# A change to a kernel

A Trainium2 kernel in raw Bass. Each change is traced through the code before it is run; then its result is given, and at the end why.

## The inputs

From the reference program:

~~~python
kernel_name = 'mk_cond_resid_d4_seqx_r4_e90b1c'
~~~

The reference program's inputs, by name, type and shape:

~~~text
x: float32 [128, 64, 1024]
itok_B_8_3872: int32 [128]
itok_B_0_15: int32 [128]
itok_B_6_15: int32 [128]
itok_B_0_2: int32 [128]
L0_cond_log_dt: float32 [64]
L0_cond_C: float32 [64, 64, 2]
L0_cond_log_A_real: float32 [64, 64]
L0_cond_A_imag: float32 [64, 64]
L0_cond_D: float32 [64]
L1_cond_weights: float32 [16, 64, 64]
L2_cond_base_weight: float32 [1024, 1024]
L2_cond_base_bias: float32 [1024]
L2_cond_lora_A_w: float32 [32, 16, 1024]
L2_cond_lora_B_w: float32 [32, 1024, 16]
L3_cond_W: float32 [1024, 1024]
L3_cond_lora_A: float32 [5, 1024, 32]
L3_cond_lora_B_w: float32 [1024, 32]
~~~

## The kernel

This version passes the check below. Parts that the changes do not touch are left out, as marked.

~~~python
import math
import concourse.bass as bass
from concourse import mybir
F32, F32R = mybir.dt.float32, mybir.dt.float32r
I32, U8 = mybir.dt.int32, mybir.dt.uint8
ALU = mybir.AluOpType
ACT = mybir.ActivationFunctionType
B, C, T = 128, 64, 1024
N = 64
P = 128
K8 = T // P
S1 = 16
A2N, R2 = 32, 16
L3N, R3 = 5, 32
AR, LR = A2N * R2, L3N * R3
G = 32
HB = T // 2
TILES = B // 2
KR = 2 * R2 + 2 * R3
# ... lines 20 to 24 left out
QT = T // 4
FOLD = 3 * QT
TOEP = 3 * QT
TFOLD = FOLD - P
LAYOUT_END = 229368
def program(nc, x, steps, cond, adapter, labeler, log_dt, ssm_c, log_a_real, a_imag, ssm_d,
            mix_w, w2, bias2, lora2_a, lora2_b, w3, lora3_a, lora3_b, out):
    base = (nc.sbuf_base + 63) // 64 * 64
    def at(name, shape, dtype, offset):
        size = math.prod(shape[1:]) * mybir.dt.size(dtype)
        assert base + offset + size <= LAYOUT_END, (name, base + offset + size)
        return nc.alloc_sbuf_tensor_at(name, shape, dtype, offset=base + offset), (offset + size + 31) // 32 * 32
    half_t = K8 // 2
    dense0, o_dense1 = at("dense0", [P, 2, half_t, T], F32R, 0)
    dense1, o_lora2 = at("dense1", [P, 2, half_t, T], F32R, o_dense1)
    lora2_in, o = at("lora2_in", [P, K8, AR], F32, o_lora2)
    lora3_in, o = at("lora3_in", [P, K8, LR], F32, o)
    mix, o_b3t = at("mix", [P, S1, C], F32, o)
    b3t, o_bias = at("b3t", [P, T], F32, o_b3t)
    bias_row, o = at("bias_row", [1, T], F32, o_bias)
    kern_rows, _ = at("kern_rows", [C, T], F32, o_b3t)
    fold_rows, _ = at("fold_rows", [C, FOLD], F32, o_bias)
    ident, o = at("ident", [P, P], F32, o)
    index, o = at("index", [1, 3 * B], I32, o)
    mask, o_phase = at("mask", [P, T], U8, o)
# ... lines 50 to 57 stand in the diff
    assert o <= o_lora2
    waste, _ = at("waste", [P, T], F32, o_lora2 + 4 * K8 * AR)
    b2raw, o = at("b2raw", [P, K8, AR], F32, o_lora2)
    p2, o_p3 = at("p2", [P, K8, T], F32, o_phase)
    p3, o_st = at("p3", [P, 2, K8, T], F32R, o_p3)
    staged, o = [], o_st
    for i in range(2):
        t, o = at(f"staged{i}", [P, 2, K8, P], F32R, o)
        staged.append(t)
# ... lines 67 to 74 stand in the diff
    bias_col, o = at("bias_col", [P, K8], F32, o)
    bias_p3, o = at("bias_p3", [P, K8], F32, o)
    lora_a_raw, o = at("lora_a_raw", [P, AR // P, T], F32, o_phase)
    b2_out, o = at("b2_out", [P, 2, T], F32R, o)
    c_out = []
    for i in range(AR // P + 1):
        t, o = at(f"c_out{i}", [P, LR], F32, o)
        c_out.append(t)
    hmask, o = at("hmask", [KR, P], F32, o)
    hc, hm, hs = [], [], []
    for name, two, shape, dtype in (("hc", hc, [KC, P], F32), ("hm", hm, [KR, P], F32), ("hs", hs, [KR + 1, 2, P], F32R)):
        for i in range(2):
            t, o = at(f"{name}{i}", shape, dtype, o)
            two.append(t)
    assert o <= o_p3
    stack, o_stacks = [], o_phase
# ... lines 91 to 97 stand in the diff
        return t
    logs, exps = nat("logs", N + 1), nat("exps", N + 1)
    e_k, e_f, e_q, e_2k = (nat(f"e_{n}", N + 1) for n in "kfqs")
    e_i = nat("e_i", N + 1, I32)
    aim, cri = nat("aim", N), nat("cri", 2 * N)
    decay, angle, em1, turns, frac, sin1, sinh, cosm1, zr, zi, den, nr, ni, tmp, tmp2 = (
        nat(f"n_{n}", N) for n in range(15))
    par = nat("par", 4 * 2 * N)
# ... lines 106 to 122 stand in the diff
    assert o <= o_staged_end
    o = o_p3
    def pair(name, shape, dtype=F32):
        nonlocal o
        two = []
        for i in range(2):
            t, o = at(f"{name}{i}", shape, dtype, o)
            two.append(t)
        return two
    x1_in = pair("x1_in", [P, T])
# ... lines 133 to 138 left out
    ps = [nc.alloc_psum_tensor(f"ps{i}", [P, T], F32) for i in range(4)]
    kern_d = nc.dram_tensor("kern_d", [C, T + P], F32).ap()
    fold_d = nc.dram_tensor("fold_d", [C, FOLD], F32).ap()
    x1_d = nc.dram_tensor("x1_d", [B, C, T], F32).ap()
    b2_d = nc.dram_tensor("b2_d", [A2N, R2, 2, T], F32).ap()
    c_d = nc.dram_tensor("c_d", [AR + 1, LR], F32).ap()
# ... lines 145 to 161 stand in the diff
    sem = nc.alloc_semaphore
    in_small, in_later, in_bias, in_la, in_b2, in_a3, in_b3, in_mix = (
        sem(f"in_{n}") for n in ("small", "later", "bias", "la", "b2", "a3", "b3", "mix"))
    in_w3 = [sem(f"in_w3_{i}") for i in range(K8)]
    in_w2 = [sem(f"in_w2_{i}") for i in range(K8)]
    consts = sem("consts")
    chain = sem("chain")
# ... lines 169 to 174 stand in the diff
    w3_ready, p2_ready, mix_ready = sem("w3_ready"), sem("p2_ready"), sem("mix_ready")
    job_done, job_hi = sem("job_done"), sem("job_hi")
    job_free = sem("job_free")
    staged_hi, staged_lo = sem("staged_hi"), sem("staged_lo")
    kern_ready, kern_stored = sem("kern_ready"), sem("kern_stored")
# ... lines 180 to 182 left out
    bias_ready = sem("bias_ready")
    b2_hi, b2_stored = sem("b2_hi"), sem("b2_stored")
    c_stored = sem("c_stored")
    def ready(eng, semaphore, value):
        if not isinstance(value, int) or value > 0:
            eng.wait_ge(semaphore, value)
    x_in = [sem(f"x_in{i}") for i in range(4)]
    x1_stored = [sem(f"x1_stored{i}") for i in range(4)]
    toep_in = [sem(f"toep_in{i}") for i in range(2)]
# ... lines 192 to 197 stand in the diff
    GROUPS = C // 4
    def over_channels(eng, body):
        for u in range(4):
            body(0, u)
        with eng.Fori(1, GROUPS) as k:
            for u in range(4):
                body(k, u)
    toep_view = bass.AP(tensor=kern_d.tensor, offset=T - TOEP, ap=[[T + P, C], [1, P], [1, TOEP]])
# ... lines 206 to 212 stand in the diff
            for to, of in ((logs[:, 0:N], log_a_real), (logs[:, N:N + 1], log_dt.unsqueeze(1)), (aim[:], a_imag)):
                sp.dma_start(to, of).then_inc(in_small, 16)
            for i in range(K8):
                cols = slice(i * P, (i + 1) * P)
                sp.dma_start(w3_raw[:, :, cols], w3.rearrange("(c p) d -> p c d", p=P)[:, :, cols]).then_inc(in_w3[i], 16)
                if i == 0:
                    sp.wait_ge(consts, 7)
                    sp.dma_start(kern_d[:, T:T + P], zero[:]).then_inc(kern_stored, 16)
            for i in range(K8):
                cols = slice(i * P, (i + 1) * P)
                sp.dma_start(p2[:, :, cols], w2.rearrange("(c p) t -> p c t", p=P)[:, :, cols]).then_inc(in_w2[i], 16)
            sp.dma_start(b3t[:], bias2.unsqueeze(0).to_broadcast([P, T])).then_inc(in_bias, 16)
            for half in range(2):
                sp.dma_start(mix[C * half:C * half + C], mix_w.rearrange("s c d -> c s d")).then_inc(in_mix, 16)
# ... lines 227 to 235 left out
            sp.dma_start(kern_d[:, 0:T].rearrange("h (q r) -> q h r", q=G), kern[:]).then_inc(kern_stored, 16)
            sp.wait_ge(kern_stored, 32)
            sp.wait_ge(bias_ready, 1)
            sp.dma_start(kern_rows[:], kern_d[:, 0:T]).then_inc(kern_back, 16)
            sp.wait_ge(fold_ready, 1)
            sp.dma_start(fold_d, fold_rows[:]).then_inc(fold_stored, 16)
# ... lines 242 to 253 stand in the diff
                sp.dma_start(xt[u][:], x[:, bass.ds(4 * k + u, 1), :].squeeze(1)).then_inc(x_in[u], 16)
            def load_toep(k, u):
                h = 4 * k + u
                ready(sp, toep_hi, h - 1)
                ready(sp, toep_lo, h - 1)
                sp.dma_start(toep_raw[u % 2][:, 0:TFOLD], fold_view[bass.ds(h, 1), :, :].squeeze(0)).then_inc(toep_in[u % 2], 16)
                sp.dma_start(toep_raw[u % 2][:, TFOLD:], toep_view[bass.ds(h, 1), :, :].squeeze(0)).then_inc(toep_in[u % 2], 16)
            def store_x1(k, u):
# ... lines 262 to 269 stand in the diff
                if loads or u < 1:
                    load_toep(k + (u + 3) // 4, (u + 3) % 4)
                    load_x(k + (u + 3) // 4, (u + 3) % 4)
                store_x1(k, u)
# ... lines 274 to 286 left out
            sp.wait_ge(b2_stored, 16 * (AR // P))
            sp.wait_ge(c_stored, 16 * (AR // P + 1))
        @block.gpsimd
        def _(pool):
            made = [0]
            def const(ins):
                made[0] += 1
                ins.then_inc(consts, 1)
# ... lines 295 to 306 left out
            for half, turns3 in enumerate(((0.25, 0.5, 0.25), (0.5, 0.75, 0.0))):
                for j, turn in enumerate(turns3):
                    const(nc.gpsimd.memset(phase[64 * half:64 * half + 64, j:j + 1], turn))
                    const(nc.gpsimd.memset(phase[64 * half:64 * half + 64, 3 + j:4 + j], turn * TWO_PI))
            const(nc.gpsimd.iota(ramp[:], pattern=[[1, T]], base=0, channel_multiplier=0,
                                 allow_small_or_imprecise_dtypes=True))
            assert made[0] == CONSTS
            steps_done = [0]
            def link(ins):
                steps_done[0] += 1
# ... lines 317 to 359 stand in the diff
                stage_low(n)
            def toep_low(k, u):
                h = 4 * k + u
                pool.wait_ge(toep_hi, h + 1)
                nc.gpsimd.tensor_tensor(toep[u % 2][:, 1], toep_raw[u % 2][:, ::-1], f(toep[u % 2][:, 0]),
                                        ALU.subtract).then_inc(toep_lo, 1)
            over_channels(pool, toep_low)
        @block.scalar
        def _(act):
            def trig(to, scale, bias):
                nc.scalar.activation(to, to, ACT.Sin, scale=scale, bias=bias).then_inc(fac_sin, 1)
            for to, of in ((cri[:], ssm_c.rearrange("h n c -> h (n c)")), (lens_i[:], steps.unsqueeze(1)),
# ... lines 372 to 375 left out
                act.dma_start(to, of).then_inc(in_later, 16)
            def high(j, to, of):
                act.wait_ge(job_done, j + 1)
                nc.scalar.activation(to, of, ACT.Copy).then_inc(job_hi, 1)
            def stage_high(n):
                if n < K8:
                    act.wait_ge(p2_ready, n + 1)
                elif n == K8:
                    act.wait_ge(in_b2, 16 * K8)
                if n >= 2:
                    act.wait_ge(job_done, STAGE_JOBS[n - 2] + 1)
                nc.scalar.activation(staged[n % 2][:, 0], STAGES[n], ACT.Copy).then_inc(staged_hi, 1)
            for i in range(K8):
                high(J_W3 + i, p3[:, 0, i, :], ps[(J_W3 + i) % 4][:])
                if i == 0:
# ... lines 391 to 414 stand in the diff
                stage_high(half_t + i + 2)
                high(J_D1 + i, dense1[:, 0, i, :], ps[(J_D1 + i) % 4][:])
            for m in range(AR // P):
                act.wait_ge(job_done, J_B2 + m + 1)
                if m >= 1:
                    act.wait_ge(b2_stored, 16 * m)
                nc.scalar.activation(b2_out[:, 0], ps[(J_B2 + m) % 4][:], ACT.Copy).then_inc(b2_hi, 1)
                if m + K8 + 2 < len(STAGES):
                    stage_high(m + K8 + 2)
            def split_high(k, u):
# ... lines 425 to 437 stand in the diff
            count = [0]
            def link(ins):
                count[0] += 1
                ins.then_inc(chain, 1)
                dve.wait_ge(chain, count[0])
            tt, ts, stt = nc.vector.tensor_tensor, nc.vector.tensor_scalar, nc.vector.scalar_tensor_tensor
            highs = [0]
            def low(j, to, of, high):
                highs[0] += 1
                dve.wait_ge(job_hi, highs[0])
                tt(to, of, f(high), ALU.subtract).then_inc(job_free, 1)
            def p3_low(i):
                low(J_W3 + i, p3[:, 1, i, :], ps[(J_W3 + i) % 4][:], p3[:, 0, i, :])
# ... lines 451 to 463 left out
            link(tt(e_q[:], e_q[:], e_2k[:], ALU.mult))
            link(tt(exps[:], e_q[:], e_2k[:], ALU.add))
            ar, step_time = exps[:, 0:N], exps[:, N:N + 1]
            link(ts(decay[:], ar, step_time, -1.0, ALU.mult, ALU.mult))
            link(ts(angle[:], aim[:], step_time, None, ALU.mult))
            link(ts(turns[:], angle[:], 1.0 / (2 * math.pi), None, ALU.mult))
            link(ts(tmp[:], turns[:], ROUND, ROUND, ALU.add, ALU.subtract))
# ... lines 471 to 488 stand in the diff
            link(nc.vector.reciprocal(den[:], den[:]))
            link(tt(nr[:], zi[:], aim[:], ALU.mult))
            link(tt(tmp[:], zr[:], ar, ALU.mult))
            link(tt(nr[:], nr[:], tmp[:], ALU.subtract))
            link(stt(nr[:], nr[:], 2.0, den[:], ALU.mult, ALU.mult))
            link(tt(ni[:], zr[:], aim[:], ALU.mult))
# ... lines 495 to 502 stand in the diff
            def both(j):
                return p4[:, j, :, :]
            def twice(t):
                return t[:].unsqueeze(1).to_broadcast([C, 2, N])
            link(nc.vector.tensor_copy(both(0), twice(decay)))
            link(nc.vector.tensor_copy(both(1), twice(turns)))
            link(tt(tmp[:], nr[:], c3[:, :, 0], ALU.mult))
            link(tt(tmp2[:], ni[:], c3[:, :, 1], ALU.mult))
            link(tt(both(2), twice(tmp), twice(tmp2), ALU.subtract))
            link(tt(tmp[:], nr[:], c3[:, :, 1], ALU.mult))
            link(tt(tmp2[:], ni[:], c3[:, :, 0], ALU.mult))
            link(tt(both(3), twice(tmp), twice(tmp2), ALU.add))
            nc.vector.tensor_copy(lens[:], lens_i[:]).then_inc(base_ready, 1)
            dve.wait_ge(base_ready, 1)
# ... lines 517 to 527 stand in the diff
            dve.wait_ge(in_bias, 16)
            dve.wait_ge(w3_ready, K8)
            for c in range(K8):
                link(nc.vector.tensor_tensor_reduce(out=waste[:], in0=w3_raw[:, c, :], in1=b3t[:], scale=1.0, scalar=0.0,
                                                    op0=ALU.mult, op1=ALU.add, accum_out=bias_p3[:, c:c + 1]))
                if c == 2:
                    dve.wait_ge(fac_turns, 1)
# ... lines 535 to 545 stand in the diff
                    return nc.vector.tensor_copy(to, of)
                return ts(to, of, scale, None, ALU.mult)
            for i in range(K8):
                copied(J_A3 + i, lora3_in[:, i, :], ps[(J_A3 + i) % 4][:, 0:LR]).then_inc(job_free, 1)
            for i in range(2):
                j = J_K + i
# ... lines 552 to 558 stand in the diff
                low(J_D1 + i, dense1[:, 1, i, :], ps[(J_D1 + i) % 4][:], dense1[:, 0, i, :])
            dve.wait_ge(kern_back, 16)
            tt(fold_rows[:], kern_rows[:, 0:FOLD], kern_rows[:, QT:T], ALU.add).then_inc(fold_ready, 1)
            for m in range(AR // P + 1):
                rows = P if m < AR // P else 1
                copied(J_C + m, c_out[m][0:rows], ps[(J_C + m) % 4][0:rows, 0:LR]).then_inc(job_free, 1)
            dve.wait_ge(fold_stored, 16)
            copied(J_ROW, bias_row[:], ps[J_ROW % 4][0:1, :]).then_inc(job_free, 1)
            copied(J_B3, b3t[:], ps[J_B3 % 4][:], 0.5).then_inc(job_free, 1)
            made = [0]
            def fix(ins):
                made[0] += 1
                ins.then_inc(fixed, 1)
# ... lines 572 to 576 left out
            fix(nc.vector.tensor_reduce(hm[0][0:2 * R2, 0:1], ident[0:2 * R2, R2:2 * R2], mybir.AxisListType.X, ALU.add))
            fix(nc.vector.tensor_copy(hmask[0:2 * R2, C:P], hm[0][0:2 * R2, 0:1].to_broadcast([2 * R2, C])))
            for v in range(2):
                for b in range(2):
                    fix(nc.vector.tensor_copy(hc[v][2 * R2:KC, b * C:(b + 1) * C],
                                              ident[2 * R2:KC, 2 * R2 + b:2 * R2 + b + 1].to_broadcast([2, C])))
                fix(nc.vector.memset(f(hs[v][KR:KR + 1, 0]), 1.0))
                fix(nc.vector.memset(f(hs[v][KR:KR + 1, 1]), 0.0))
# ... lines 585 to 599 stand in the diff
                h = 4 * k + u
                y, shared = ps[2 + u % 2], ps[1][:, (u % 2) * HB:(u % 2) * HB + QT]
                dve.wait_ge(conv_done, h + 1)
                ready(dve, unfold_done, h)
                nc.vector.tensor_copy(shared_in[:], shared).then_inc(shared_out, 1)
                dve.wait_ge(chain, mask_made)
                nc.vector.copy_predicated(xt[u][:, 0:HB], mask[:, 0:HB], y[:, 0:HB])
                dve.wait_ge(shared_out, h + 1)
                ready(dve, x1_ready, h)
                tt(unfolded[:, 0:QT], y[:, HB:HB + QT], shared_in[:], ALU.add)
                tt(unfolded[:, QT:HB], y[:, HB + QT:T], shared_in[:], ALU.subtract).then_inc(unfold_done, 1)
                dve.wait_ge(unfold_done, h + 1)
                dve.sem_inc(mask_begun, 1)
                nc.vector.copy_predicated(xt[u][:, HB:T], mask[:, HB:T], unfolded[:]).then_inc(x1_ready, 1)
            def channel(k, u, ahead=True):
# ... lines 615 to 621 stand in the diff
                for u in range(4):
                    channel(k, u)
            dve.wait_ge(b2_stored, 16 * (AR // P))
            constant = ((slice(2 * R2, 2 * R2 + R3), b3t[2 * R2:2 * R2 + R3]),
                        (slice(2 * R2 + R3, KR), b3t[2 * R2 + R3:KR]), (slice(KR, KR + 1), bias_row[:]))
            for u in range(4):
                channel(GROUPS - 1, u, ahead=u < 3)
                if u < 3:
                    rows, of = constant[u]
                    fix(nc.vector.tensor_copy(stack[0][rows, 0], of))
                    fix(tt(stack[0][rows, 1], of, f(stack[0][rows, 0]), ALU.subtract))
            assert made[0] == FIXED
        @block.tensor
        def _(pe):
# ... lines 636 to 643 stand in the diff
                    ins = mm(out_ap, lhs(i), rhs(i), start=i == 0, stop=i == K8 - 1)
                return ins
            for i in range(K8):
                t = job(J_W3 + i)
                pe.wait_ge(w3_ready, i + 1)
# ... lines 649 to 660 stand in the diff
                stages[0] += 1
                t = job(j)
                pe.wait_ge(staged_lo, n + 1)
                for half in range(2):
                    cols = slice(half * HB, (half + 1) * HB)
                    for c in range(K8):
                        for a, b in PASSES:
# ... lines 668 to 676 stand in the diff
                t = job(J_A3 + i)
                over_chunks(t[:, 0:LR], lambda c: p2[:, c, i * P:(i + 1) * P], lambda c: a3raw[:, c, :]).then_inc(job_done, 1)
            pe.wait_ge(factors, 1)
            for q in range(2):
                t = job(J_K + q)
                for h in range(C // 2):
                    c = q * C // 2 + h
                    ins = mm(t[0:G, h * G:(h + 1) * G], fac_u[:, c, :], fac_v[:, c, :], start=True, stop=True)
                ins.then_inc(job_done, 1)
# ... lines 686 to 688 left out
            for m in range(AR // P):
                t = job(J_C + m)
                over_chunks(t[:, 0:LR], lambda c: b2raw[:, c, m * P:(m + 1) * P], lambda c: a3raw[:, c, :]).then_inc(job_done, 1)
            t = job(J_C + AR // P)
            over_chunks(t[0:1, 0:LR], lambda c: bias_col[:, c:c + 1], lambda c: a3raw[:, c, :]).then_inc(job_done, 1)
            t = job(J_ROW)
            pe.wait_ge(bias_ready, 1)
            for c in range(K8):
                ins = mm(t[0:1, c * P:(c + 1) * P], bias_p3[:, c:c + 1], ident[:], start=True, stop=True)
            ins.then_inc(job_done, 1)
            t = job(J_B3)
            pe.wait_ge(in_b3, 16 * 4)
            for c in range(K8):
                ins = nc.tensor.transpose(t[:, c * P:(c + 1) * P], b3rep[:, c, :, :].rearrange("p a r -> p (a r)"), ident[:])
# ... lines 703 to 714 stand in the diff
                ready(pe, ut_lo, h)
                ready(pe, diff_ready, h)
                for i in range(K8):
                    ins = nc.tensor.transpose(ps[0][:, i * P:(i + 1) * P], xt[u][:, i * P:(i + 1) * P], ident[:])
                ins.then_inc(ut_ps, 1)
            def convolve(k, u):
# ... lines 721 to 726 stand in the diff
                for i in range(2):
                    for a, b in PASSES:
                        at_col = HB - i * P
# ... lines 730 to 739 stand in the diff
                    for a, b in PASSES:
# ... lines 741 to 748 stand in the diff
                convolve(k, u)
            for u in range(4):
                channel(0, u)
# ... lines 752 to 760 left out
    x2_ps, x2_copied, x2_hi, x2_lo = (sem(f"x2_{n}") for n in ("ps", "copied", "hi", "lo"))
# ... lines 762 to 781 left out
    with nc.Block() as block:
        @block.sync
        def _(sp):
# ... lines 785 to 789 left out
            def load_stack(k, v):
# ... lines 791 to 793 left out
                for b in range(2):
# ... lines 795 to 800 left out
                    sp.dma_start(c_gath[v][2 * R2 + b:2 * R2 + b + 1, cols], c_d[AR:AR + 1, bass.ds(l * R3, R3)]).then_inc(c_landed[v], 16)
# ... lines 802 to 819 left out
        def _(pool):
# ... lines 821 to 826 left out
            def gather(k, v):
# ... lines 828 to 830 left out
                for b in range(2):
                    s = pool.value_load(index[0:1, bass.ds(2 * n + b, 1)], min_val=0, max_val=S1 - 1)
                    rows = slice(b * C, (b + 1) * C)
                    ins = nc.gpsimd.tensor_copy(m_gath[v][rows, b * C:(b + 1) * C], mix[rows, bass.ds(s, 1), :].squeeze(1))
                ins.then_inc(gathered_m, 1)
                pool.wait_ge(gathered_m, n + 1)
                ready(pool, h2_ps, n - 1)
                for b in range(2):
# ... lines 839 to 842 left out
                    ins = nc.gpsimd.tensor_copy(a_gath[v][:, :, c:c + R3], lora3_in[:, :, bass.ds(l * R3, R3)])
                ins.then_inc(gathered_a, 1)
# ... lines 845 to 852 left out
        def _(act):
            def x2_high(k, v):
# ... lines 855 to 858 left out
                nc.scalar.activation(x2t[v][:, 0], x2f[v][:], ACT.Copy).then_inc(x2_hi, 1)
            def tile(k, v):
# ... lines 861 to 866 left out
                nc.scalar.activation(y_out[v][:, 0:HB], ps[2 + v][:, 0:HB], ACT.Copy).then_inc(y_left, 1)
# ... lines 868 to 870 left out
        def _(dve):
            tt = nc.vector.tensor_tensor
            def x2_copy(k, v):
# ... lines 874 to 877 left out
                nc.vector.tensor_copy(x2f[v][:], ps[0][:].rearrange("p (i m) -> p i m", i=K8)).then_inc(x2_copied, 1)
                dve.wait_ge(x2_hi, n + 1)
                tt(x2t[v][:, 1], x2f[v][:], f(x2t[v][:, 0]), ALU.subtract).then_inc(x2_lo, 1)
            def adapter_inputs(k, v):
# ... lines 882 to 884 left out
                low = ps[1][0:KR, v * HB:v * HB + P]
                tt(hm[v][:], low, hmask[:], ALU.mult).then_inc(h_sum, 1)
                tt(hc[v][0:2 * R2], low[0:2 * R2], hmask[0:2 * R2], ALU.mult).then_inc(h2_ready, 1)
            def low_rank(k, v):
# ... lines 889 to 892 left out
                tt(hm[v][:], hm[v][:], ps[1][0:KR, v * HB + P:v * HB + 2 * P], ALU.add).then_inc(h_sum, 1)
# ... lines 894 to 896 left out
                tt(hs[v][0:KR, 1], hm[v][:], f(hs[v][0:KR, 0]), ALU.subtract).then_inc(h_lo, 1)
            def tile(k, v):
# ... lines 899 to 906 left out
                nc.vector.tensor_copy(y_out[v][:, HB:T], ps[2 + v][:, HB:T]).then_inc(y_right, 1)
# ... lines 908 to 910 left out
        def _(pe):
            mm = nc.tensor.matmul
            PASSES = ((0, 0), (0, 1), (1, 0))
            def mixing(k, v):
# ... lines 915 to 919 left out
                for i in range(K8):
                    ins = mm(ps[0][:, i * P:(i + 1) * P], x1_in[v][:, i * P:(i + 1) * P], m_gath[v][:], start=True, stop=True)
                ins.then_inc(x2_ps, 1)
            def low_rank(k, v):
# ... lines 924 to 927 left out
                for i in range(K8):
                    ins = mm(ps[1][0:KR, v * HB:v * HB + P], a_gath[v][:, i, :], x2f[v][:, i, :],
                             start=i == 0, stop=i == K8 - 1)
                ins.then_inc(h2_ps, 1)
            def adapters(k, v):
                pe.wait_ge(c_landed[v], 64 * k + 64)
                pe.wait_ge(h2_ready, 2 * k + v + 1)
                mm(ps[1][0:KR, v * HB + P:v * HB + 2 * P], c_gath[v][:], hc[v][:], start=True, stop=True).then_inc(h_ps, 1)
            def dense(k, v):
# ... lines 937 to 953 left out
                for a in range(2):
                    for b in range(2 - a):
                        for half in range(2):
                            cols = slice(half * HB, (half + 1) * HB)
                            ins = mm(y[:, cols], hs[v][:, a, :], stack[v][:, b, cols], start=False, stop=a == 1)
                ins.then_inc(y_ps, 1)
# ... lines 960 to 969 left out
def kernel(**inputs):
# ... lines 971 to 975 left out
    for name in _INS:
        a = np.ascontiguousarray(inputs[name])
        arrays[f"in_{name}"] = a
        args.append(nc.dram_tensor(f"in_{name}", a.shape, mybir.dt.from_np(a.dtype), kind="ExternalInput").ap())
    args.append(nc.dram_tensor("out_0", (B, C, T), F32, kind="ExternalOutput").ap())
# ... lines 981 to 983 left out
~~~

## The check

Each version is built for the chip and then run in the instruction-level simulator with its race detector on. The run must end, and the outputs must be finite and agree with the reference within bounds. A version can fail by a data race, a semaphore race, a deadlock, NaN or inf, wrong values, a read of memory that it has not written, or a refusal by the build. The simulator fills memory that was never written with NaN and refuses most reads of bytes that still belong to an earlier tile.

## Change 1, to the kernel above

~~~diff
--- before.py
+++ after.py
@@ -50,8 +50,8 @@
     w3_raw, o = at("w3_raw", [P, K8, T], F32, 0)
     assert o <= o_dense1
     fac_u, o = at("fac_u", [P, C, G], F32, o_dense1)
-    fac_v, o = at("fac_v", [P, C, G], F32, o)
-    fac_w, o_fac_t = at("fac_w", [P, C, G], F32, o)
+    fac_v, o_fac_w = at("fac_v", [P, C, G], F32, o)
+    fac_w, o_fac_t = at("fac_w", [P, C, G], F32, o_fac_w)
     fac_t, o = at("fac_t", [P, C, G], F32, o_fac_t)
     kern, _ = at("kern", [G, C, G], F32, o_fac_t)
     ramp, _ = at("ramp", [P, T], F32, o_fac_t)
@@ -67,8 +67,8 @@
     o_staged_end = o
     a3raw, o = at("a3raw", [P, K8, LR], F32, o)
     b3rep, o = at("b3rep", [P, K8, 4, R3], F32, o)
-    part, o = at("part", [P, 4, C], F32, o)
-    grid, o = at("grid", [P, 2, G], F32, o)
+    part, o_grid = at("part", [P, 4, C], F32, o)
+    grid, o = at("grid", [P, 2, G], F32, o_grid)
     phase, o = at("phase", [P, 6], F32, o)
     last, o = at("last", [G, 1], F32, o)
     dcol, o = at("dcol", [G, C], F32, o)
@@ -91,7 +91,7 @@
     for i in range(2):
         t, o_stacks = at(f"stack{i}", [KR + 1, 2, T], F32R, o_stacks)
         stack.append(t)
-    o = o_st
+    o = o_dense1
     def nat(name, cols, dtype=F32, parts=C):
         nonlocal o
         t, o = at(name, [parts, cols], dtype, o)
@@ -106,17 +106,23 @@
     lens_i, lens = nat("lens_i", 1, I32, P), nat("lens", 1, parts=P)
     bias8 = nat("bias8", P, parts=K8)
     zero = nat("zero", P)
-    assert o <= o_staged_end, o - o_staged_end
-    ut, dt, toep, toep_raw, xt = [], [], [], [], []
+    assert o <= o_fac_w
+    toep_raw0, o = at("toep_raw0", [P, TOEP + TFOLD], F32, o_staged_end)
+    xt0, o = at("xt0", [P, T], F32, o)
+    assert o <= o_grid
+    toep_raw, xt = [toep_raw0], [xt0]
+    ut, dt, toep, utf, tri = [], [], [], [], []
     o = o_p3
-    for names, two, shape, dtype in (("ut", ut, [P, 2, K8, P], F32R), ("dt", dt, [P, 2, 2, P], F32R),
-                                     ("toep", toep, [P, 2, TOEP + TFOLD], F32R),
-                                     ("toep_raw", toep_raw, [P, TOEP + TFOLD], F32),
-                                     ("xt", xt, [P, T], F32), ("xt_", xt, [P, T], F32)):
-        for i in range(2):
-            t, o = at(f"{names}{i}", shape, dtype, o)
-            two.append(t)
-    quarter1, o = at("quarter1", [P, 2, P], F32, o)
+    for name, to, count, shape, dtype in (
+            ("ut", ut, 2, [P, 2, K8, P], F32R),
+            ("dt", dt, 2, [P, 2, 2, P], F32R),
+            ("utf", utf, 2, [P, 3, P], F32),
+            ("toep", toep, 2, [P, 2, TOEP + TFOLD], F32R),
+            ("tri", tri, 2, [P, P], F32),
+            ("toep_raw", toep_raw, 1, [P, TOEP + TFOLD], F32), ("xt", xt, 3, [P, T], F32)):
+        for i in range(count):
+            t, o = at(f"{name}_{i}", shape, dtype, o)
+            to.append(t)
     udiff, o = at("udiff", [P, 2, P], F32, o)
     shared_in, o = at("shared_in", [P, QT], F32, o)
     unfolded, o = at("unfolded", [P, HB], F32, o)
@@ -145,17 +151,20 @@
     def f(ap):
         return ap.bitcast(F32)
     J_W3 = 0
-    J_PAR = J_W3 + K8
-    J_D0 = J_PAR + 1
-    J_A3 = J_D0 + half_t
+    J_PAR = J_W3 + K8 + 1
+    J_D0 = (J_PAR - 1, J_PAR + 1, J_PAR + 2, J_PAR + 3)
+    J_A3 = J_D0[-1] + 1
     J_K = J_A3 + K8
     J_D1 = J_K + 2
     J_C = J_D1 + half_t
     J_ROW = J_C + AR // P + 1
     J_B3 = J_ROW + 1
     J_B2 = J_B3 + 1
-    J_LA = J_B2 + AR // P
-    JOBS = J_LA + K8
+    JOBS = J_B2 + AR // P
+    LA_PS = (2, 3, 1)
+    LA_ACT, LA_VECTOR = (3, 5, 7), (0, 1, 2, 4, 6)
+    def freed(j):
+        return j + 1 if j < J_PAR else j
     SMALL, LATER = 3, 7
     CONSTS = 7 + 12 + 1
     FIXED = 6 + 2 * 4 + 6
@@ -169,6 +178,9 @@
     pchain = sem("pchain")
     base_ready = sem("base_ready")
     trig_in, trig_out = sem("trig_in"), sem("trig_out")
+    part_ready = sem("part_ready")
+    fac_sum, fac_mid = sem("fac_sum"), sem("fac_mid")
+    la_done, la_vector, la_scalar = sem("la_done"), sem("la_vector"), sem("la_scalar")
     fac_turns, fac_decay = sem("fac_turns"), sem("fac_decay")
     fac_arg, fac_sin, fac_exp = sem("fac_arg"), sem("fac_sin"), sem("fac_exp")
     factors = sem("factors")
@@ -192,6 +204,7 @@
     toep_hi, toep_lo = sem("toep_hi"), sem("toep_lo")
     ut_ps, ut_hi, ut_lo = sem("ut_ps"), sem("ut_hi"), sem("ut_lo")
     diff_ready, dt_hi, dt_lo = sem("diff_ready"), sem("dt_hi"), sem("dt_lo")
+    tri_ready, utf_ready = sem("tri_ready"), sem("utf_ready")
     shared_out, unfold_done = sem("shared_out"), sem("unfold_done")
     conv_done, x1_ready = sem("conv_done"), sem("x1_ready")
     mask_begun = sem("mask_begun")
@@ -206,7 +219,7 @@
     fold_view = bass.AP(tensor=fold_d.tensor, offset=0, ap=[[FOLD, C], [1, P], [1, TFOLD]])
     b2_rows = b2_d.rearrange("a r h t -> (a r) h t")
     STAGES = [p2[:, :, i * P:(i + 1) * P] for i in range(K8)] + [b2raw[:, :, i * P:(i + 1) * P] for i in range(AR // P)]
-    STAGE_JOBS = list(range(J_D0, J_D0 + half_t)) + list(range(J_D1, J_D1 + half_t)) + list(range(J_B2, J_B2 + AR // P))
+    STAGE_JOBS = list(J_D0) + list(range(J_D1, J_D1 + half_t)) + list(range(J_B2, J_B2 + AR // P))
     with nc.Block() as block:
         @block.sync
         def _(sp):
@@ -242,12 +255,9 @@
             sp.wait_ge(job_done, J_C)
             sp.dma_start(lora_a_raw[:], lora2_a.rearrange("(c a) r t -> (a r) c t", c=AR // P)).then_inc(in_la, 16)
             for m in range(AR // P + 1):
-                sp.wait_ge(job_free, J_C + m + 1)
+                sp.wait_ge(job_free, freed(J_C + m))
                 rows = P if m < AR // P else 1
                 sp.dma_start(c_d[m * P:m * P + rows], c_out[m][0:rows]).then_inc(c_stored, 16)
-            for m in range(AR // P):
-                sp.wait_ge(job_free, J_B2 + m + 1)
-                sp.dma_start(b2_rows[m * P:(m + 1) * P], f(b2_out[:])).then_inc(b2_stored, 16)
             def load_x(k, u):
                 if not isinstance(k, int) or k > 0:
                     sp.wait_ge(x1_stored[u], 16 * k)
@@ -262,8 +272,14 @@
                 sp.wait_ge(x1_ready, 4 * k + u + 1)
                 sp.dma_start(x1_d[:, bass.ds(4 * k + u, 1), :].squeeze(1), xt[u][:]).then_inc(x1_stored[u], 16)
             sp.wait_ge(fold_stored, 16)
-            sp.wait_ge(job_done, J_LA)
-            for u in range(3):
+            sp.wait_ge(job_done, J_B3 + 1)
+            load_x(0, 0)
+            load_toep(0, 0)
+            for m in range(AR // P):
+                sp.wait_ge(job_free, freed(J_B2 + m))
+                sp.dma_start(b2_rows[m * P:(m + 1) * P], f(b2_out[:])).then_inc(b2_stored, 16)
+            sp.wait_ge(job_done, JOBS)
+            for u in range(1, 3):
                 load_x(0, u)
                 load_toep(0, u)
             def channel(k, u, loads=True):
@@ -317,43 +333,40 @@
                 ins.then_inc(pchain, 1)
                 pool.wait_ge(pchain, steps_done[0])
             tt = nc.gpsimd.tensor_tensor
+            def stage_low(n):
+                pool.wait_ge(staged_hi, n + 1)
+                tt(staged[n % 2][:, 1], STAGES[n], f(staged[n % 2][:, 0]), ALU.subtract).then_inc(staged_lo, 1)
             for weights, landed, added in ((w3_raw, in_w3, w3_ready), (p2, in_w2, p2_ready)):
                 for i in range(K8):
                     block_of = weights[:, i, i * P:(i + 1) * P]
                     pool.wait_ge(landed[i], 16)
                     tt(block_of, block_of, ident[:], ALU.add).then_inc(added, 1)
+                    if weights is p2 and i in (1, 3):
+                        stage_low(i // 2)
             def across(j):
                 return part[:, j, :].unsqueeze(2).to_broadcast([P, C, G])
             def steps_of(j):
                 return grid[:, j, :].unsqueeze(1).to_broadcast([P, C, G])
-            def stage_low(n):
-                pool.wait_ge(staged_hi, n + 1)
-                tt(staged[n % 2][:, 1], STAGES[n], f(staged[n % 2][:, 0]), ALU.subtract).then_inc(staged_lo, 1)
-            pool.wait_ge(job_free, J_PAR + 1)
-            stage_low(0)
+            pool.wait_ge(part_ready, 1)
+            pool.wait_ge(kern_stored, 16)
             tt(fac_v[:], across(1), steps_of(0), ALU.mult).then_inc(fac_turns, 1)
+            stage_low(2)
             tt(fac_t[:], across(0), steps_of(0), ALU.mult).then_inc(fac_decay, 1)
-            stage_low(1)
             pool.wait_ge(fac_exp, 1)
             pool.wait_ge(fac_sin, 1)
             link(tt(fac_u[:], fac_u[:], fac_t[:], ALU.mult))
-            link(tt(fac_u[:], fac_u[:], across(2), ALU.mult))
-            pool.wait_ge(fac_sin, 2)
-            link(tt(fac_w[:], fac_w[:], fac_t[:], ALU.mult))
-            stage_low(2)
-            link(tt(fac_w[:], fac_w[:], across(3), ALU.mult))
-            link(tt(fac_u[:], fac_u[:], fac_w[:], ALU.add))
-            link(tt(fac_v[:], across(1), steps_of(1), ALU.mult))
-            tt(fac_t[:], across(0), steps_of(1), ALU.mult).then_inc(fac_turns, 1)
+            tt(fac_u[:], fac_u[:], across(2), ALU.mult).then_inc(fac_sum, 1)
+            pool.wait_ge(fac_arg, 2)
+            tt(fac_v[:], across(1), steps_of(1), ALU.mult).then_inc(fac_turns, 1)
             stage_low(3)
-            pool.wait_ge(fac_exp, 2)
-            pool.wait_ge(fac_sin, 3)
-            tt(fac_v[:], fac_w[:], fac_t[:], ALU.mult).then_inc(factors, 1)
+            pool.wait_ge(fac_mid, 1)
+            tt(fac_t[:], across(0), steps_of(1), ALU.mult).then_inc(fac_decay, 1)
             pool.wait_ge(in_mix, 32)
-            pool.wait_ge(factors, 1)
+            pool.wait_ge(fac_decay, 2)
             for half in range(2):
                 rows = slice(C * half, C * half + C)
                 link(tt(mix[rows], mix[rows], ident[rows, C * half:C * half + C].unsqueeze(1).to_broadcast([C, S1, C]), ALU.add))
+            pool.wait_ge(pchain, steps_done[0])
             for n in range(4, len(STAGES)):
                 if n == K8:
                     pool.wait_ge(in_b2, 16 * K8)
@@ -391,24 +404,25 @@
                     act.wait_ge(trig_in, 1)
                     nc.scalar.activation(sin1[:], frac[:], ACT.Sin, scale=TWO_PI).then_inc(trig_out, 1)
                     nc.scalar.activation(sinh[:], frac[:], ACT.Sin, scale=TWO_PI / 2).then_inc(trig_out, 1)
-            act.wait_ge(job_free, J_PAR + 1)
-            act.wait_ge(kern_stored, 16)
             stage_high(0)
             stage_high(1)
+            stage_high(2)
             act.wait_ge(fac_decay, 1)
             nc.scalar.activation(fac_t[:], fac_t[:], ACT.Exp).then_inc(fac_exp, 1)
             act.wait_ge(fac_arg, 1)
             trig(fac_u[:], -TWO_PI, phase[:, 3:4])
             act.wait_ge(fac_arg, 2)
             trig(fac_w[:], -TWO_PI, phase[:, 4:5])
+            stage_high(3)
+            act.wait_ge(bias_ready, 1)
             for i in range(half_t):
-                stage_high(i + 2)
-                if i == 0:
-                    act.wait_ge(bias_ready, 1)
-                high(J_D0 + i, dense0[:, 0, i, :], ps[(J_D0 + i) % 4][:])
+                high(J_D0[i], dense0[:, 0, i, :], ps[J_D0[i] % 4][:])
+                if i in (0, 2):
+                    stage_high(4 + i // 2)
                 if i == 1:
                     act.wait_ge(fac_arg, 3)
                     trig(fac_w[:], -TWO_PI, phase[:, 5:6])
+                    act.wait_ge(fac_decay, 2)
                     nc.scalar.activation(fac_t[:], fac_t[:], ACT.Exp).then_inc(fac_exp, 1)
             act.wait_ge(kern_stored, 32)
             for i in range(half_t):
@@ -425,13 +439,20 @@
                 h = 4 * k + u
                 act.wait_ge(toep_in[u % 2], 64 * k + 32 * (u // 2) + 32)
                 ready(act, conv_done, h - 1)
+                nc.scalar.activation(tri[u % 2][:], toep_raw[u % 2][:, :TOEP + TFOLD - P - 1:-1], ACT.Copy).then_inc(tri_ready, 1)
                 nc.scalar.activation(toep[u % 2][:, 0], toep_raw[u % 2][:, ::-1], ACT.Copy).then_inc(toep_hi, 1)
                 act.wait_ge(ut_ps, h + 1)
-                nc.scalar.activation(quarter1[:], ps[0][:, QT:2 * QT].rearrange("p (i b) -> p i b", i=2), ACT.Copy)
-                nc.scalar.activation(ut[u % 2][:, 0], ps[0][:].rearrange("p (i b) -> p i b", i=K8),
-                                     ACT.Copy).then_inc(ut_hi, 1)
+                xp = ps[0][:].rearrange("p (i b) -> p i b", i=K8)
+                nc.scalar.activation(utf[u % 2][:, 0:2], xp[:, 2:4], ACT.Copy)
+                nc.scalar.activation(ut[u % 2][:, 0], xp, ACT.Copy).then_inc(ut_hi, 1)
+                nc.scalar.activation(utf[u % 2][:, 2], xp[:, K8 - 1], ACT.Copy).then_inc(utf_ready, 1)
                 act.wait_ge(diff_ready, h + 1)
                 nc.scalar.activation(dt[u % 2][:, 0], udiff[:], ACT.Copy).then_inc(dt_hi, 1)
+                if isinstance(h, int) and h == 0:
+                    for i in LA_ACT:
+                        act.wait_ge(la_done, i + 1)
+                        nc.scalar.activation(lora2_in[:, i, :], ps[LA_PS[i % 3]][:, 0:AR], ACT.Copy).then_inc(la_scalar, 1)
+            act.wait_ge(job_done, JOBS)
             over_channels(act, split_high)
         @block.vector
         def _(dve):
@@ -471,18 +492,23 @@
             dve.wait_ge(chain, count[0])
             tt(frac[:], turns[:], tmp[:], ALU.subtract).then_inc(trig_in, 1)
             p3_low(0)
+            p3_low(1)
             exp_parts(decay[:], e_k[:, 0:N], e_f[:, 0:N], e_q[:, 0:N], e_2k[:, 0:N], e_i[:, 0:N])
             link(tt(e_q[:, 0:N], e_q[:, 0:N], e_2k[:, 0:N], ALU.mult))
             link(ts(e_f[:, 0:N], e_2k[:, 0:N], 1.0, None, ALU.subtract))
             link(tt(em1[:], e_q[:, 0:N], e_f[:, 0:N], ALU.add))
-            p3_low(1)
             p3_low(2)
+            p3_low(3)
+            p3_low(4)
             dve.wait_ge(trig_out, 2)
             link(tt(tmp[:], sinh[:], sinh[:], ALU.mult))
             link(ts(cosm1[:], tmp[:], -2.0, None, ALU.mult))
             link(stt(zr[:], cosm1[:], 1.0, em1[:], ALU.add, ALU.mult))
             link(tt(zr[:], zr[:], cosm1[:], ALU.add))
             link(stt(zi[:], em1[:], 1.0, sin1[:], ALU.add, ALU.mult))
+            p3_low(5)
+            p3_low(6)
+            p3_low(7)
             link(tt(tmp[:], ar, ar, ALU.mult))
             link(tt(den[:], aim[:], aim[:], ALU.mult))
             link(tt(den[:], den[:], tmp[:], ALU.add))
@@ -495,8 +521,6 @@
             link(tt(tmp[:], zi[:], ar, ALU.mult))
             link(tt(ni[:], ni[:], tmp[:], ALU.add))
             link(stt(ni[:], ni[:], -2.0, den[:], ALU.mult, ALU.mult))
-            p3_low(3)
-            p3_low(4)
             dve.wait_ge(in_later, 16 * LATER)
             c3 = cri[:].rearrange("h (n c) -> h n c", c=2)
             p4 = par[:].rearrange("h (j d n) -> h j d n", j=4, d=2)
@@ -517,11 +541,9 @@
             dve.wait_ge(consts, CONSTS)
             link(ts(mask[:], ramp[:], lens[:], None, ALU.is_lt))
             mask_made = count[0]
-            for i in range(5, K8):
-                p3_low(i)
             dve.wait_ge(job_done, J_PAR + 1)
             link(nc.vector.tensor_copy(part[:], ps[J_PAR % 4][:, 0:4 * C].rearrange("p (j h) -> p j h", j=4)))
-            nc.vector.tensor_copy(bias_col[:], ps[J_PAR % 4][:, 4 * C:4 * C + K8]).then_inc(job_free, 1)
+            nc.vector.tensor_copy(bias_col[:], ps[J_PAR % 4][:, 4 * C:4 * C + K8]).then_inc(part_ready, 1)
             def reduced(to, of, j):
                 link(ts(to, of, phase[:, j:j + 1], ROUND, ALU.add, ALU.add))
                 stt(to, to, ROUND, of, ALU.subtract, ALU.subtract).then_inc(fac_arg, 1)
@@ -535,11 +557,25 @@
                     reduced(fac_u[:], fac_v[:], 0)
                     reduced(fac_w[:], fac_v[:], 1)
             nc.vector.memset(waste[:, 0:1], 0.0).then_inc(bias_ready, 1)
+            def across(j):
+                return part[:, j, :].unsqueeze(2).to_broadcast([P, C, G])
+            dve.wait_ge(part_ready, 1)
+            dve.wait_ge(fac_exp, 1)
+            dve.wait_ge(fac_sin, 2)
+            tt(fac_w[:], fac_w[:], fac_t[:], ALU.mult).then_inc(fac_mid, 1)
+            dve.wait_ge(fac_mid, 1)
+            link(tt(fac_w[:], fac_w[:], across(3), ALU.mult))
+            dve.wait_ge(fac_sum, 1)
+            link(tt(fac_u[:], fac_u[:], fac_w[:], ALU.add))
             for i in range(half_t):
-                low(J_D0 + i, dense0[:, 1, i, :], ps[(J_D0 + i) % 4][:], dense0[:, 0, i, :])
-                if i == 0:
+                if i == 2:
                     dve.wait_ge(fac_turns, 2)
                     reduced(fac_w[:], fac_v[:], 2)
+                if i == 3:
+                    dve.wait_ge(fac_exp, 2)
+                    dve.wait_ge(fac_sin, 3)
+                    tt(fac_v[:], fac_w[:], fac_t[:], ALU.mult).then_inc(factors, 1)
+                low(J_D0[i], dense0[:, 1, i, :], ps[J_D0[i] % 4][:], dense0[:, 0, i, :])
             def copied(j, to, of, scale=None):
                 dve.wait_ge(job_done, j + 1)
                 if scale is None:
@@ -552,7 +588,7 @@
                 dve.wait_ge(job_done, j + 1)
                 nc.vector.tensor_copy(kern[:, i * C // 2:(i + 1) * C // 2, :],
                                       ps[j % 4][0:G, :].rearrange("q (h r) -> q h r", r=G)).then_inc(job_free, 1)
-            dve.wait_ge(job_free, J_K + 2)
+            dve.wait_ge(job_free, freed(J_K + 1))
             link(ts(dcol[:], dcol[:], 1.0, last[:], ALU.add, ALU.mult))
             tt(kern[:, :, G - 1], kern[:, :, G - 1], dcol[:], ALU.add).then_inc(kern_ready, 1)
             for i in range(half_t):
@@ -585,15 +621,16 @@
             for m in range(AR // P):
                 dve.wait_ge(b2_hi, m + 1)
                 tt(b2_out[:, 1], ps[(J_B2 + m) % 4][:], f(b2_out[:, 0]), ALU.subtract).then_inc(job_free, 1)
-            for i in range(K8):
-                copied(J_LA + i, lora2_in[:, i, :], ps[(J_LA + i) % 4][:, 0:AR]).then_inc(job_free, 1)
+            def a2_copied(i):
+                dve.wait_ge(la_done, i + 1)
+                nc.vector.tensor_copy(lora2_in[:, i, :], ps[LA_PS[i % 3]][:, 0:AR]).then_inc(la_vector, 1)
             def transposed_low(k, u):
                 h = 4 * k + u
-                dve.wait_ge(ut_hi, h + 1)
+                dve.wait_ge(utf_ready, h + 1)
                 tt(ut[u % 2][:, 1], ps[0][:].rearrange("p (i b) -> p i b", i=K8), f(ut[u % 2][:, 0]),
                    ALU.subtract).then_inc(ut_lo, 1)
                 ready(dve, dt_lo, h)
-                tt(udiff[:], ps[0][:, 0:QT].rearrange("p (i b) -> p i b", i=2), quarter1[:], ALU.subtract).then_inc(diff_ready, 1)
+                tt(udiff[:], ps[0][:, 0:QT].rearrange("p (i b) -> p i b", i=2), utf[u % 2][:, 0:2], ALU.subtract).then_inc(diff_ready, 1)
                 dve.wait_ge(dt_hi, h + 1)
                 tt(dt[u % 2][:, 1], udiff[:], f(dt[u % 2][:, 0]), ALU.subtract).then_inc(dt_lo, 1)
             def masked(k, u):
@@ -615,7 +652,11 @@
                 if ahead:
                     transposed_low(k + (u + 1) // 4, (u + 1) % 4)
                 masked(k, u)
+            for i in (0, 1, 2):
+                a2_copied(i)
             transposed_low(0, 0)
+            for i in (4, 6):
+                a2_copied(i)
             for u in range(4):
                 channel(0, u)
             with dve.Fori(1, GROUPS - 1) as k:
@@ -636,8 +677,10 @@
             mm = nc.tensor.matmul
             PASSES = ((0, 0), (0, 1), (1, 0))
             def job(j):
-                if j >= 4:
-                    pe.wait_ge(job_free, j - 3)
+                if j - 4 == J_PAR:
+                    pe.wait_ge(part_ready, 1)
+                elif j >= 4:
+                    pe.wait_ge(job_free, freed(j - 4))
                 return ps[j % 4]
             def over_chunks(out_ap, lhs, rhs):
                 for i in range(K8):
@@ -649,12 +692,6 @@
                 for c in range(K8):
                     ins = nc.tensor.transpose(t[:, c * P:(c + 1) * P], w3_raw[:, c, i * P:(i + 1) * P], ident[:])
                 ins.then_inc(job_done, 1)
-            t = job(J_PAR)
-            pe.wait_ge(base_ready, 1)
-            pe.wait_ge(in_later, 16 * LATER)
-            for q in range(4):
-                nc.tensor.transpose(t[:, q * C:(q + 1) * C], par[:, q * 2 * N:(q + 1) * 2 * N], ident[0:C, 0:C])
-            nc.tensor.transpose(t[:, 4 * C:4 * C + K8], bias8[:], ident[0:K8, 0:K8]).then_inc(job_done, 1)
             stages = [0]
             def split_job(j):
                 n = stages[0]
@@ -668,9 +705,16 @@
                             ins = mm(t[:, cols], staged[n % 2][:, a, c, :], p3[:, b, c, cols],
                                      start=c == a == b == 0, stop=c == K8 - 1 and a == 1)
                 ins.then_inc(job_done, 1)
-            pe.wait_ge(job_free, J_W3 + K8)
-            for i in range(half_t):
-                split_job(J_D0 + i)
+            pe.wait_ge(job_free, freed(J_W3 + K8 - 1))
+            split_job(J_D0[0])
+            t = job(J_PAR)
+            pe.wait_ge(base_ready, 1)
+            pe.wait_ge(in_later, 16 * LATER)
+            for q in range(4):
+                nc.tensor.transpose(t[:, q * C:(q + 1) * C], par[:, q * 2 * N:(q + 1) * 2 * N], ident[0:C, 0:C])
+            nc.tensor.transpose(t[:, 4 * C:4 * C + K8], bias8[:], ident[0:K8, 0:K8]).then_inc(job_done, 1)
+            for i in range(1, half_t):
+                split_job(J_D0[i])
             pe.wait_ge(p2_ready, K8)
             pe.wait_ge(in_a3, 16 * K8)
             for i in range(K8):
@@ -703,12 +747,6 @@
             ins.then_inc(job_done, 1)
             for m in range(AR // P):
                 split_job(J_B2 + m)
-            pe.wait_ge(in_la, 16)
-            for i in range(K8):
-                t = job(J_LA + i)
-                for c in range(AR // P):
-                    ins = nc.tensor.transpose(t[:, c * P:(c + 1) * P], lora_a_raw[:, c, i * P:(i + 1) * P], ident[:])
-                ins.then_inc(job_done, 1)
             def transpose_x(k, u):
                 h = 4 * k + u
                 pe.wait_ge(x_in[u], 16 * k + 16)
@@ -721,6 +759,7 @@
                 h = 4 * k + u
                 pe.wait_ge(toep_lo, h + 1)
                 pe.wait_ge(dt_lo, h + 1)
+                pe.wait_ge(tri_ready, h + 1)
                 ready(pe, x1_ready, h - 1)
                 y, xs, ds, tp = ps[2 + u % 2], ut[u % 2], dt[u % 2], toep[u % 2]
                 shared = ps[1][:, (u % 2) * HB:(u % 2) * HB + QT]
@@ -730,10 +769,12 @@
                         mm(shared, ds[:, a, i, :], tp[:, b, at_col:at_col + QT],
                            start=i == a == b == 0, stop=i == a == 1)
                 for half in range(2):
-                    for i in range(half_t):
+                    for i in range(half_t - 1):
                         for a, b in PASSES:
                             mm(y[:, half * HB + i * P:(half + 1) * HB], xs[:, a, half * half_t + i, :], tp[:, b, 0:HB - i * P],
-                               start=i == a == b == 0, stop=half == 0 and i == half_t - 1 and a == 1)
+                               start=i == a == b == 0, stop=False)
+                    mm(y[:, (half + 1) * HB - P:(half + 1) * HB], utf[u % 2][:, 1 + half, :], tri[u % 2][:],
+                       start=False, stop=half == 0)
                 for i in range(half_t):
                     to = HB if i >= 2 else HB + QT
                     at_col = TOEP + HB - i * P - P
@@ -741,8 +782,23 @@
                         ins = mm(y[:, to:to + QT], xs[:, a, i, :], tp[:, b, at_col:at_col + QT],
                                  start=False, stop=i == half_t - 1 and a == 1)
                 ins.then_inc(conv_done, 1)
-            pe.wait_ge(job_free, JOBS)
+            pe.wait_ge(job_free, freed(JOBS - 2))
+            assert (JOBS - 2) % 4 == 0
             transpose_x(0, 0)
+            pe.wait_ge(in_la, 16)
+            for i in range(K8):
+                t = ps[LA_PS[i % 3]]
+                if i == 2:
+                    pe.wait_ge(job_free, freed(JOBS - 1))
+                if i - 3 in LA_ACT:
+                    pe.wait_ge(la_scalar, LA_ACT.index(i - 3) + 1)
+                elif i >= 3:
+                    pe.wait_ge(la_vector, LA_VECTOR.index(i - 3) + 1)
+                for c in range(AR // P):
+                    ins = nc.tensor.transpose(t[:, c * P:(c + 1) * P], lora_a_raw[:, c, i * P:(i + 1) * P], ident[:])
+                ins.then_inc(la_done, 1)
+            pe.wait_ge(la_scalar, len(LA_ACT))
+            pe.wait_ge(la_vector, len(LA_VECTOR))
             def channel(k, u, ahead=True):
                 if ahead:
                     transpose_x(k + (u + 1) // 4, (u + 1) % 4)
~~~

### Trace

1. The diff, in order.
- Layout: `nat` tiles move from `o_st` (staged) to `o_dense1`, under `fac_u`/`fac_v`. `toep_raw0` and `xt0` go over `a3raw`/`b3rep`/`part`. New `utf` and `tri`; `quarter1` goes.
- Jobs: J_PAR moves behind the first D0 job, the eight LA jobs leave the job count, `freed(j)` is added, and J_PAR frees by `part_ready`.
- New semaphores: `part_ready`, `fac_sum`, `fac_mid`, `la_*`, `tri_ready`, `utf_ready`.
- SP: first x/toep load moves ahead of the b2 stores.
- Pool: staging earlier; some factor products move to DVE.
- ACT: stage/high order, `tri`/`utf` copies, three LA copies.
- DVE: `p3_low` order, factor products, five LA copies.
- PE: J_PAR placement, LA transposes after `transpose_x(0, 0)`, last diagonal block as one F32 matmul.

2. Space. `nat` bytes: seven 65-column tiles at 288 = 2016, `aim` 256, `cri` 512, fifteen at 256 = 3840, `par` 2048, the two `lens` 64, `bias8` 512, `zero` 512. The total is 9760, against `assert o <= o_fac_w` at 16384. The upper overlay: `toep_raw0` 1408*4 = 5632 plus `xt0` 4096 = 9728. The room is `a3raw` 5120 + `b3rep` 8*4*32*4 = 4096 + `part` 1024 = 10240, so `assert o <= o_grid` holds. From `o_p3`: ut 16384, dt 4096, utf 3072, toep 22528, tri 1024, toep_raw 5632, xt 12288, udiff 1024, shared_in 1024, unfolded 2048 = 69120, below `o_staged_end` at 81920. No overlap with `toep_raw0`.

3. Can fac writes hit live `nat` bytes? Pool writes `fac_v` after `part_ready` and `kern_stored` 16. `part_ready` follows DVE's `job_done` J_PAR+1, so PE has finished `par` and `bias8`; `lens` was read by the linked mask op earlier; the DMA out of `zero` is the `kern_stored` 16. Can the second `kern_stored` DMA supply that 16? It waits for `kern_ready`, which needs `factors`, which needs this `fac_v`. It cannot. `fac_u` is written by DVE only after `fac_turns` 1. `ramp` shares `fac_t`, and is read by the mask op before `part_ready`.

4. Job numbers. W3 is 0..7, D0 = 8, 10, 11, 12, PAR = 9, A3 = 13..20, K = 21, 22, D1 = 23..26, C = 27..31, ROW 32, B3 33, B2 34..37, JOBS 38. `job_free` after job 8 is 9, after job 10 is 10: `freed` gives 9 and 10. Job 12 waits 9 (job 8); job 13 takes the `J_PAR` arm; job 14 waits 10; job 17 waits 13. PE's `job_done` order is 8, 9, 10, so `j + 1` still fits. The `job_hi` order W3, D0, D1 matches DVE's lows.

5. Does the early part deadlock? DVE gives `trig_in` before `p3_low(0)`; ACT does both sines after its first high; `p3_low(1)` then follows. W3 jobs 4..7 need `job_free` 1..4, given before DVE's wait on `trig_out`. PE waits for 8, runs job 8 on `staged_lo` 1, which Pool gives inside the p2 loop at i=1; ACT's `stage_high(0)` needs only `p2_ready` 1. `stage_low(1)` at i=3 needs `staged_hi` 2, which needs `p2_ready` 2. PAR then needs `base_ready`, already signalled. No cycle here.

6. Factor chain. Pool: turns 1, `stage_low(2)` (ACT waits `job_done` 9), decay 1. ACT: exp, sin on `fac_u`, sin on `fac_w`, then `stage_high(3)` on `job_done` 11; PE job 10 needs `staged_lo` 2 and `job_free` 7, both there. Pool multiplies `fac_u` and signals `fac_sum`; DVE multiplies `fac_w` and signals `fac_mid`. Pool rewrites `fac_v` after `fac_arg` 2 (DVE's reads finished) and `fac_t` after `fac_mid` 1 and its own linked read. DVE's sum waits for `fac_sum`. No access is left open.

7. Second half: DVE does lows of jobs 8 and 10, waits `fac_turns` 2, makes `fac_arg` 3. ACT's high of job 8, `stage_high(4)` (`job_done` 12) and high of job 10 precede its wait on `fac_arg` 3; job 11 needs only `staged_lo` 3. After sin and exp, high of 11; DVE at i=3 has `fac_exp` 2 and `fac_sin` 3, overwrites `fac_v`, and signals `factors`. `stage_high(5)` waits job 12, which needs `job_free` 9 and `staged_lo` 4. All are supplied. dense0 writes come after `bias_ready`, so `w3_raw` is finished with.

8. Early loads. `sp.wait_ge(job_done, J_B3 + 1)` covers the last readers of `a3raw` (C) and `b3rep` (B3); bytes from 9728 up are unaffected, and `part` was consumed before K. SP then stores b2, so ACT's `b2_stored` waits progress. `xt[1]`, `xt[2]` and `toep_raw[1]` lie in p3 and wait for JOBS. ACT's `ut`/`utf` writes into p3 sit behind `act.wait_ge(job_done, JOBS)`.

9. LA rotation. `freed(36)` = 36 frees ps[0], ps[2] and ps[3]; i=2 waits 37 for ps[1]. i=3,4,5 wait `la_vector` 1,2,3; i=6 waits `la_scalar` 1 (copy 3); i=7 waits `la_vector` 4 (copy 4). DVE copies 0,1,2, does `transposed_low(0,0)`, then 4 and 6. ACT reaches copy 3 after `diff_ready` 1 and `dt_hi`, both independent of LA 3. The pair ends, and PE waits for 3 and 5 before the convolutions reuse ps[1..3]. `lora2_in` covers `b2raw`, whose staging reads precede the B2 jobs that precede `la_done`.

10. `utf`: 0:2 holds blocks 2,3 and slot 2 holds block 7, so `1 + half` picks blocks 3 and 7, as the removed i=3 did. `:TOEP + TFOLD - P - 1:-1` runs 1407 down to 1280: 128 columns, equal to `toep[:, 0:128]`. The full F32 product accumulates with `start=False` inside a bank opened by i=0; each half is 512 fp32, one bank. Both operands are F32, SBUF to PSUM.

11. Who orders `utf` and `tri`? DVE waits `utf_ready`, the last of three ACT copies; the Trainium skill's PSUM page says ScalarE's queue is strict FIFO, so `ut` and `utf[0:2]` precede it. PE waits `dt_lo`, which follows that DVE wait, and `tri_ready`. At reuse ACT has `conv_done` h-1, the conv of channel h-2. ps[0] is rewritten after `ut_lo`, itself after `utf_ready`, so ACT and PE do not meet in that bank. `toep_raw` is reloaded after `toep_hi`, issued behind the `tri` read on ACT.

12. Some SP lines between loads are left out, so their thresholds cannot be checked against the new numbering. Nothing printed shows a fault. The riskiest access is the early `xt0`/`toep_raw0` load over `a3raw` and `b3rep`, closed by `sp.wait_ge(job_done, J_B3 + 1)`. The forecast is a pass.

Verdict before the run: it passes the check (chance of passing: 83 in 100).

### Result

The version passed the check.

## Why change 1 passed

A near version failed with a data race:

~~~text
RaceCondition: Single-core race (core 0)
WRITE(toep_raw0_128) without proper synchronization with prior op READ(toep_raw0_128) which is Activation instruction #48, but this WRITE is only synchronized with Activation instructions through #47. The current op is SDMA packets on HWDGE queue of SP (qSPDynamicHW) engines 0,1,2,3,4,5,6,7,8,9,10,11,12,13,14,15 (#64 on engine 0).
Prior Instruction I-691 : ACT Activation out=[dt.float32@tri_0_138_set:[[128, 128], [1, 128]]] in=[dt.float32@toep_raw0_128_set+1407:[[1408, 128], [-1, 128]], 0, 1, 0] func=ActivationFunctionType.Copy  update:S[tri_ready]++1
[cut]
~~~

From that version to this one:

~~~diff
--- before.py
+++ after.py
@@ -440,6 +440,6 @@
                 act.wait_ge(toep_in[u % 2], 64 * k + 32 * (u // 2) + 32)
                 ready(act, conv_done, h - 1)
+                nc.scalar.activation(tri[u % 2][:], toep_raw[u % 2][:, :TOEP + TFOLD - P - 1:-1], ACT.Copy).then_inc(tri_ready, 1)
                 nc.scalar.activation(toep[u % 2][:, 0], toep_raw[u % 2][:, ::-1], ACT.Copy).then_inc(toep_hi, 1)
-                nc.scalar.activation(tri[u % 2][:], toep_raw[u % 2][:, :TOEP + TFOLD - P - 1:-1], ACT.Copy).then_inc(tri_ready, 1)
                 act.wait_ge(ut_ps, h + 1)
                 xp = ps[0][:].rearrange("p (i b) -> p i b", i=K8)
~~~

The easiest place to break is the new read of `toep_raw` into `tri`. The buffer has two slots, and SP reloads one for channel h after `ready(sp, toep_hi, h - 1)` and `ready(sp, toep_lo, h - 1)`. Those values cover channel h-2, which used the same slot, and SP does not wait on `tri_ready`.

So the `tri` read must be covered by `toep_hi`. Here it is: the `tri` copy stands ahead of the copy ending `.then_inc(toep_hi, 1)` on ACT, and the Trainium skill's PSUM page calls the ScalarE queue strict FIFO.

The near version had the two copies swapped. Its message names the pair: the SP DMA into `toep_raw0` against Activation #48, the `tri_0` copy, with the DMA "only synchronized with Activation instructions through #47". #47 is likely the `toep_hi` copy. The rule, from code and message: a wait on a compute instruction's increment covers what that instruction and the compute ahead of it on that engine did, not a later read. `toep_lo` follows `toep_hi`, so it adds nothing for `tri`.

The other overlay, `toep_raw0` and `xt0` over `a3raw` and `b3rep`, is held by `sp.wait_ge(job_done, J_B3 + 1)`. The simulator pass does not settle the chip; there it is not run.

The trace in hindsight. The forecast was right. Step 11 decided it: "`toep_raw` is reloaded after `toep_hi`, issued behind the `tri` read on ACT" is the order whose reversal failed. Step 12 ranked the early `xt0`/`toep_raw0` load as riskiest; the near run failed at the reload instead.

Two details are false. Step 5, "needs `base_ready`, already signalled": DVE signals it after `p3_low(7)` and further links, so PE may reach `pe.wait_ge(base_ready, 1)` first; nothing in that path needs job 8. Step 7, "job 11 needs only `staged_lo` 3": `job(11)` also waits `job_free` 8, met before the first D0 job.

Step 12 leaves thresholds on unprinted SP lines open; the pass settles them for the simulator.

To carry over. When a change adds a second compute reader of a double-buffered tile, check that the semaphore its reloader waits on is incremented by that reader, by a later compute instruction or an explicit drain on the reader's engine, or by an instruction behind that drain or behind a wait for one of these, not only by an earlier one.
